# A change to a kernel

A Trainium2 kernel in raw Bass. Each change is traced through the code before it is run; then its result is given, and at the end why.

## The inputs

The reference program's inputs, by name, type and shape:

~~~text
x: float32 [12500, 256]
src: int32 [200000]
dst: int32 [200000]
edge_attr_96: float32 [200000, 96]
L0_gnn_u: float32 [8, 64]
L0_gnn_W1: float32 [608, 1024]
L0_gnn_b1: float32 [1024]
L0_gnn_W2: float32 [1024, 256]
L0_gnn_b2: float32 [256]
L1_gnn_W1: float32 [256, 256]
L1_gnn_att_src1: float32 [4, 64]
L1_gnn_att_dst1: float32 [4, 64]
L1_gnn_b1: float32 [256]
L1_gnn_W2: float32 [256, 256]
L1_gnn_att_src2: float32 [1, 256]
L1_gnn_att_dst2: float32 [1, 256]
L1_gnn_b2: float32 [256]
~~~

## The kernel

This version passes the check below. Parts that the changes do not touch are left out, as marked.

~~~python
import numpy as np
from contextlib import ExitStack, contextmanager
import concourse.bass as bass
from concourse import mybir
F32 = mybir.dt.float32
BF16 = mybir.dt.bfloat16
I32 = mybir.dt.int32
ALU = mybir.AluOpType
ACT = mybir.ActivationFunctionType
AX = mybir.AxisListType
P = 128
XF = 256
# ... lines 13 to 21 left out
        self.NT = -(-nodes // (14 * P)) * 14
# ... lines 23 to 29 left out
def stage(nc, tag):
    used = []
    def sem(name):
        used.append(nc.alloc_semaphore(f"{tag}_{name}"))
# ... lines 34 to 45 left out
def structure(nc, s, io, dr, keep):
    NT, NP, NI, KT, NB, ET, EP = s.NT, s.NP, s.NI, s.KT, s.NB, s.ET, s.EP
    EW = EP // P
    JB = 14
    with stage(nc, "structure") as (c, sem):
# ... lines 51 to 99 left out
        def _(sp):
# ... lines 101 to 108 left out
        def _(g):
# ... lines 110 to 137 left out
        def _(pe):
# ... lines 139 to 146 left out
            pe.transpose(pp[0][0:NT, 0:P], end[:, :], keep["ident"][:, :]).then_inc(t_out, 1)
# ... lines 148 to 150 left out
            pe.transpose(pp[0][:, 0:NT], cntT[:, :], keep["ident"][0:NT, 0:NT])
            for k in range(KT):
                pe.matmul(pp[0][:, 256 + k:257 + k], started[:, k * P:(k + 1) * P], ones_b[0:NT, :],
                          start=True, stop=True, skip_group_check=True)
# ... lines 155 to 160 left out
        def _(a):
# ... lines 162 to 168 left out
        def _(v):
# ... lines 170 to 242 left out
def masks(nc, s, dr, keep):
    NI, KT, NB = s.NI, s.KT, s.NB
    with stage(nc, "masks") as (c, sem):
        sb = lambda n, sh, dt=F32: c.enter_context(nc.sbuf_tensor(n, sh, dt))
        D, Nx, S = keep["D"], keep["Nx"], keep["S"]
# ... lines 248 to 258 left out
        both = sb("both", [1, NI])
# ... lines 260 to 270 left out
        def _(v):
# ... lines 272 to 335 left out
        def _(pe):
            pe.wait_ge(ready, 1)
            for n, (q, k0, w) in enumerate(groups):
                if n >= 3:
                    pe.wait_ge(evac, n - 2)
                for k in range(k0, k0 + w):
                    mm = pe.transpose(pt[n % 3][:, k - k0, :], (isl, srcf)[q][:, k, :], keep["ident"][:, :])
                mm.then_inc(tr, 1)
            pe.wait_ge(ready, 2)
            for m in range(3):
                pe.transpose(pt[3][0:KT, m, :], ends[:, m, :], keep["ident"][:, :])
            pe.transpose(pt[3][0:5, 3, :], ncol[:, :], keep["ident"][:, :]).then_inc(tr, 1)
        @block.sync
        def _(sp):
            sp.wait_ge(ready, 2)
            sp.dma_start(dr["tab"].rearrange("(k p) f -> p k f", p=P),
                         tab[:, :, :, :].rearrange("p k m e -> p k (m e)")).then_inc(stored, 16)
            for q in range(5):
                sp.dma_start(dr["drow"][q].rearrange("(k p) e -> p k e", p=P), drow[:, :, q, :]).then_inc(stored, 16)
            sp.wait_ge(ready, 3)
            sp.dma_start(dr["ends"].rearrange("m (k p) -> k m p", p=P), endsT[:, :, :]).then_inc(stored, 16)
            sp.wait_ge(stored, 32 + 80)
            sp.dma_start(rowt[:, :, :], dr["ends"].unsqueeze(0)).then_inc(seg, 16)
            sp.wait_ge(ready, 4)
            sp.dma_start(dr["rec"].unsqueeze(0), rec[:, :, :]).then_inc(stored, 16)
            sp.wait_ge(stored, 48 + 80)
def node_tiles(nc, eng, s, keep, b):
    return nc.values_load_multi_w_load_instructions(
        keep["jrow"][0:1, bass.ds(b * TB, TB)], engines=(eng.engine,), min_val=0, max_val=s.NT - 1,
        skip_runtime_bounds_check_because="an item's node tile is a count of tiles begun, NT at most")[1]
def over_batches(eng, NB, step):
    step(-1, 1, agg=False)
    with eng.Fori(0, (NB - 2) // 2) as turn:
        for par in (0, 1):
            step(turn, par)
    step((NB - 2) // 2, 0, ahead=False)
    step((NB - 2) // 2, 1, chain=False, ahead=False)
def attention(nc, s, H, keep, dr, table, acc, adt):
    NT, NI, NB = s.NT, s.NI, s.NB
    W = XF + 2 * H
    HT = H * TB
    D = XF // H
    QT = TB // 4
    DP = 8
    G = 4
    DG = 2 if H > 1 else 1
    DEFER = 4
    with stage(nc, f"attention{H}") as (c, sem):
        sb = lambda n, sh, dt=F32: c.enter_context(nc.sbuf_tensor(f"{n}{H}", sh, dt))
        rows = sb("rows_", [P, 2, TB, W])
        onehot = sb("onehot_", [P, 2, TB, P])
        drow = sb("drow_", [P, 2, TB, P], BF16)
        onehotT = sb("onehotT_", [P, TB, P], BF16)
        idx = sb("idx_", [P, 2, TB], I32)
        tab = sb("tab_", [HT, 2, 5, P])
        ad = sb("ad_", [P, TB, H])
        z0 = sb("z0_", [P, TB, H])
        z = sb("z_", [P, H, TB])
        loc = sb("loc_", [HT, P])
        m1 = sb("m1_", [HT, P])
        mx = sb("mx_", [HT, P])
        zm = sb("zm_", [HT, P])
        wt = sb("wt_", [HT, P])
        recs = sb("recs_", [1, 2, 3, H, SLOTS])
        carried = sb("carried_", [1, 2])
        lrow = sb("lrow_", [1, H, SLOTS])
        arow = sb("arow_", [1, H, SLOTS])
        R = sb("R_", [1, H, SLOTS])
        Q = sb("Q_", [1, H, SLOTS])
        cd = sb("cd_", [1, 2, H, TB])
        mf = sb("mf_", [1, H])
        fa = sb("fa_", [1, H])
        fe = sb("fe_", [1, H])
        hot = sb("hot_", [1, 2, P])
        scale = sb("scale_", [P, 2, H])
        pQ = [c.enter_context(nc.psum_tensor(f"pQ{i}{H}", [P, QT, P], F32)) for i in range(2)]
        pA = c.enter_context(nc.psum_tensor(f"pA{H}", [P, 512], F32))
        pS = c.enter_context(nc.psum_tensor(f"pS{H}", [P, 512], F32))
        pG = [c.enter_context(nc.psum_tensor(f"pG{i}{H}", [P, 512], F32)) for i in range(4)]
        pAD = pS[:, 0:3 * HT].rearrange("p (t m h) -> p t m h", m=3, h=H)
        pW = pA[:, 0:2 * HT].rearrange("p (m h t) -> p m h t", m=2, h=H)
# ... lines 417 to 422 stand in the diff
        drow_in = [sem("drow_in0"), sem("drow_in1")]
        tabs_used, near_ready, near_used = sem("tabs_used"), sem("near_ready"), sem("near_used")
        blank = sem("blank")
        ad_ready, z_ready, zT_ready, loc_ready = sem("ad_ready"), sem("z_ready"), sem("zT_ready"), sem("loc_ready")
        edge_ready, cd_ready, fexp_ready, cols_ready = sem("edge_ready"), sem("cd_ready"), sem("fexp_ready"), sem("cols_ready")
        scale_ready, zm_ready, wt_ready, w_rows = sem("scale_ready"), sem("zm_ready"), sem("wt_ready"), sem("w_rows")
        w_copied, max_copied, aggregated = sem("w_copied"), sem("max_copied"), sem("aggregated")
        weighed_dve, weighed_act = sem("weighed_dve"), sem("weighed_act")
        ad_summed = sem("ad_summed")
        added, rescaled, grown, vec = sem("added"), sem("rescaled"), sem("grown"), sem("vec_")
        pool_passed, pe_passed = sem("pool_passed"), sem("pe_passed")
        TAB_DMAS = 16 * (H + 2)
        block = c.enter_context(nc.Block())
        @block.sync
        def _(sp):
            def load(b, par, turn):
                if turn is not None:
                    sp.wait_ge(gath_in[par], turn * 16 * TB + 16 * TB)
                sp.dma_start(idx[:, par, :], keep["src"][:, bass.ds(b * TB, TB)]).then_inc(idx_in[par], 16)
                if turn is not None:
                    sp.wait_ge(near_ready, b * DP - DP)
                sp.dma_start(drow[0:5, par, :, :], dr["drow"][:, bass.ds(b * TB, TB), :]).then_inc(drow_in[par], 16)
                if turn is not None:
                    sp.wait_ge(tabs_used, b - 1)
                for h in range(H):
                    sp.dma_start(tab[h * TB:(h + 1) * TB, par, :, :].rearrange("t m e -> t (m e)"),
                                 dr["tab"][bass.ds(b * TB, TB), :]).then_inc(tabs_in[par], 16)
                rec = dr["rec"][bass.ds(b, 1), :]
                sp.dma_start(recs[:, par, :, :, :],
                             rec[:, 0:3 * SLOTS].rearrange("o (m k) -> o m k", m=3).unsqueeze(2)
                             .to_broadcast([1, 3, H, SLOTS])).then_inc(tabs_in[par], 16)
                sp.dma_start(carried[:, par:par + 1], rec[:, REC - 1:REC]).then_inc(tabs_in[par], 16)
            sp.wait_ge(blank, 1)
            load(0, 0, None)
            load(1, 1, None)
            with sp.Fori(0, (NB - 2) // 2) as turn:
                for par in (0, 1):
                    load(turn * 2 + (2 + par), par, turn)
        @block.gpsimd
        def _(g):
            def gather(par, turn):
                g.wait_ge(idx_in[par], 16 if turn is None else turn * 16 + 32)
                for k in range(TB):
                    if turn is not None:
                        g.wait_ge(aggregated, turn * 2 * TB + (par * TB + k + 1))
                        g.sem_inc(pool_passed, 1)
                    g.indirect_dma_start(
                        out=rows[:, par, k, 0:XF + H], out_offset=None, in_=table,
                        in_offset=bass.IndirectOffsetOnAxis(ap=idx[:, par, k:k + 1], axis=0),
                    ).then_inc(gath_in[par], 16)
            gather(0, None)
            gather(1, None)
            with g.Fori(0, (NB - 2) // 2) as turn:
                for par in (0, 1):
# ... lines 477 to 494 stand in the diff
            def destinations(m, tiles):
                for k in range(TB):
                    if k % QT == 0:
                        pe.wait_ge(near_used, m * DP + (k // QT + 1))
                    mm = pe.matmul(pAD[:, k, :, :].rearrange("p m h -> p (m h)"), onehotT[:, k, :],
                                   adt[:, bass.ds(tiles[k], 1), :, :].rearrange("p o m h -> p (o m h)"),
                                   start=True, stop=True, skip_group_check=True)
                mm.then_inc(ad_ready, 1)
            def aggregate(b, par, ks):
                for k in ks:
                    if k % QT == 0:
                        pe.wait_ge(near_used, b * DP + (QT + k // QT + 1))
                    if k % G == 0 and k < DG * G:
                        pe.wait_ge(weighed_dve, b * DG + (DG + k // G + 1))
                    elif k >= DG * G:
                        pe.wait_ge(weighed_act, b * (TB - DG * G) + (k - DG * G + 1))
                    pe.wait_ge(added, b * TB + (k + 1))
                    pe.matmul(pG[k % 4][:, 0:W], onehot[:, par, k, :], rows[:, par, k, :],
                              start=True, stop=True).then_inc(aggregated, 1)
            def step(turn, par, agg=True, chain=True, ahead=True):
                b, n = turn * 2 + par, turn * 2 + (par + 1)
                if ahead:
                    tiles = node_tiles(nc, pe, s, keep, n + 1)
                if chain:
                    spans(n, 1 - par, 0)
                    spans(n, 1 - par, 1)
# ... lines 521 to 540 stand in the diff
                    pe.transpose(psC[:, 0:1], cd[:, 0, :, :].rearrange("o h t -> o (h t)"), keep["ident"][0:1, 0:1])
                    pe.transpose(psC[:, 1:2], cd[:, 1, :, :].rearrange("o h t -> o (h t)"),
                                 keep["ident"][0:1, 0:1]).then_inc(cols_ready, 1)
                    pe.wait_ge(fexp_ready, n + 1)
                    pe.wait_ge(weighed_dve, n * DG + DG)
                    pe.wait_ge(max_copied, n + 1)
                    pe.sem_inc(pe_passed, 1)
                    pe.matmul(psF, hot[:, 0, :], fe[:, :], start=True, stop=False, skip_group_check=True)
# ... lines 549 to 556 stand in the diff
                    pe.sem_inc(pe_passed, 1)
                    pe.transpose(pW[:, 0, :, :].rearrange("p h t -> p (h t)"), wt[:, :], keep["ident"][0:HT, 0:HT])
                    pe.transpose(pW[:, 1, :, :].rearrange("p h t -> p (h t)"), mx[:, :],
                                 keep["ident"][0:HT, 0:HT]).then_inc(w_rows, 1)
                if ahead:
                    destinations(n + 1, tiles)
            pe.sem_inc(cols_ready, 1)
            pe.sem_inc(w_rows, 1)
            for q in range(4):
                spans_T(0, 0, q, first=True)
            destinations(0, node_tiles(nc, pe, s, keep, 0))
            over_batches(pe, NB, step)
        @block.scalar
        def _(a):
            def hots(n, par, qs):
                for q in qs:
                    a.wait_ge(near_ready, n * DP + (QT + q + 1))
                    a.activation(onehot[:, par, q * QT:(q + 1) * QT, :].rearrange("p k e -> p (k e)"),
                                 pQ[q % 2][:, :, :].rearrange("p k e -> p (k e)"), ACT.Relu).then_inc(near_used, 1)
            def hots_T(m, qs, first=False):
                for q in qs:
                    a.wait_ge(near_ready, m * DP + (q + 1))
                    if q == 0 and not first:
                        a.wait_ge(ad_ready, m)
                    a.activation(onehotT[:, q * QT:(q + 1) * QT, :].rearrange("p k e -> p (k e)"),
                                 pQ[q % 2][:, :, :].rearrange("p k e -> p (k e)"), ACT.Relu).then_inc(near_used, 1)
            def step(n, par, ahead=True):
                a.wait_ge(added, n * TB + (4 - TB) if not isinstance(n, int) or n else 4)
                hots(n, par, range(4))
                if ahead:
                    hots_T(n + 1, (0, 1))
                a.wait_ge(cd_ready, n + 1)
                a.wait_ge(cols_ready, n * 2 + 1)
                a.activation(fe[:, :], fa[:, :], ACT.Exp).then_inc(fexp_ready, 1)
                a.wait_ge(cols_ready, n * 2 + 3)
                a.activation(scale[:, par, :], psF, ACT.Copy).then_inc(scale_ready, 1)
                if ahead:
                    hots_T(n + 1, (2, 3))
                a.wait_ge(zm_ready, n + 1)
                a.wait_ge(w_rows, n + 1)
                a.activation(wt[:, :], zm[:, :], ACT.Exp).then_inc(wt_ready, 1)
                a.wait_ge(w_rows, n + 2)
                a.activation(rows[:, par, :, XF:XF + H], pW[:, 0, :, :].rearrange("p h t -> p t h"),
                             ACT.Copy).then_inc(w_copied, 1)
                a.wait_ge(w_copied, n + 1)
                for k in range(DG * G, TB):
                    for h in range(H):
                        at = rows[:, par, k, h * D:(h + 1) * D]
                        ins = a.activation(at, at, ACT.Copy, scale=rows[:, par, k, XF + h:XF + h + 1])
                    ins.then_inc(weighed_act, 1)
            hots_T(0, range(4), first=True)
            step(0, 0)
            with a.Fori(0, (NB - 2) // 2) as turn:
                step(turn * 2 + 1, 1)
                step(turn * 2 + 2, 0)
            step(NB - 1, 1, ahead=False)
        @block.vector
        def _(v):
            OPS = 12
            def linked(n, between):
                def done(ins, k):
                    ins.then_inc(vec, 1)
                    between()
                    v.wait_ge(vec, n * OPS + (k + 2))
                return done
            def scores(n, par, half, between):
                done = linked(n, between)
                v.wait_ge(ad_ready, n + 1)
                v.tensor_reduce(ad[:, :, :].unsqueeze(3), pAD.rearrange("p t m h -> p t h m"),
                                AX.X, ALU.add).then_inc(ad_summed, 1)
                between()
                v.wait_ge(ad_summed, n + 1)
                v.wait_ge(gath_in[par], half * 16 * TB + 16 * TB)
                done(v.tensor_tensor(z0[:, :, :], rows[:, par, :, XF:XF + H], ad[:, :, :], ALU.add), 1)
                zv = z0[:, :, :].rearrange("p t h -> p h t")
                v.scalar_tensor_tensor(out=z[:, :, :], in0=zv, scalar=0.2, in1=zv,
                                       op0=ALU.mult, op1=ALU.max).then_inc(z_ready, 1)
            def local_maxima(n, par, half, between):
                done = linked(n, between)
                v.wait_ge(tabs_in[par], half * TAB_DMAS + TAB_DMAS)
                v.wait_ge(zT_ready, n + 1)
# ... lines 638 to 675 left out
            def weight(n, par):
                v.wait_ge(w_copied, n + 1)
                v.tensor_tensor(rows[:, par, :, XF + H:W], pW[:, 1, :, :].rearrange("p h t -> p t h"),
# ... lines 679 to 693 left out
            def add(b, par, tiles, k):
# ... lines 695 to 697 left out
                at = acc[:, bass.ds(tiles[k], 1), 0:W].rearrange("p o w -> p (o w)")
                v.tensor_tensor(at, at, pG[k % 4][:, 0:W], ALU.add).then_inc(added, 1)
            def step(turn, par, agg=True, chain=True, ahead=True):
                b, n, npar, half = turn * 2 + par, turn * 2 + (par + 1), 1 - par, turn + par
# ... lines 702 to 731 left out
class At:
    def __init__(self, turn, k, per=2):
        self.turn, self.k, self.per = turn, k, per
        self.n = turn * per + k
        self.par = k % 2
        self.slot = k % per
        self.half = turn + k // per
    def plus(self, d):
        return At(self.turn, self.k + d, self.per)
def steps(eng, first, loop_first, loop_end, end, step, per=2):
    for n in range(first, loop_first):
        step(At(0, n, per), n)
    turns = max(0, (loop_end - loop_first) // per)
    if turns:
        with eng.Fori(0, turns) as turn:
            for k in range(per):
                step(At(turn, loop_first + k, per), None)
    for n in range(loop_first + per * turns, end):
        step(At(0, n, per), n)
def edge_scan(nc, s, io, dr):
# ... lines 752 to 757 left out
    with stage(nc, "edge_scan") as (c, sem):
# ... lines 759 to 765 left out
        ident = c.enter_context(nc.sbuf_tensor("ident_ef", [P, P], F32))
# ... lines 767 to 778 left out
        def _(sp):
# ... lines 780 to 796 left out
        def _(g):
# ... lines 798 to 801 left out
        def _(pe):
            def turn_rows(at, i):
                pe.wait_ge(scanned, at.n * NC + (i + 3))
                pe.sem_inc(passed, 1)
                for r in range(RPC):
                    pe.wait_ge(copied, at.n * (NC * RPC) + (i * RPC + r + 1))
                    pe.sem_inc(passed, 1)
                    for k in range(PT):
                        e0 = i * CH + (r * PT + k) * P
                        for m in range(2):
                            mm = pe.transpose(pR[(i * RPC + r) % 4][:, k, m * EF:(m + 1) * EF],
                                              run[:, at.par, m, e0:e0 + P], ident[0:EF, 0:EF])
# ... lines 814 to 835 left out
        def _(a):
# ... lines 837 to 856 left out
        def _(v):
# ... lines 858 to 872 left out
            v.tensor_scalar(ident[:, :], ident_i[:, :], 0.0, None, ALU.is_equal).then_inc(setup, 1)
# ... lines 874 to 884 left out
def node_mlp(nc, s, io, dr, keep):
    NT, NS = s.NT, s.NT // 2
# ... lines 887 to 892 left out
    with stage(nc, "node_mlp") as (c, sem):
        sb = lambda n, sh, dt=F32: c.enter_context(nc.sbuf_tensor(n, sh, dt))
        pb = lambda n: c.enter_context(nc.psum_tensor(n, [P, 512], F32))
# ... lines 896 to 926 left out
        pHT, pF0, pF1, pM2, pG, pGo = pb("pHT"), pb("pF0"), pb("pF1"), pb("pM2"), pb("pG_"), pb("pGo")
# ... lines 928 to 950 left out
        def all_steps(eng, step, first=-1):
            steps(eng, first, LOOP, LOOP_END, NS + 1, step)
        @block.sync
        def _(sp):
# ... lines 955 to 984 left out
        def _(g):
# ... lines 986 to 998 left out
            all_steps(g, step, first=0)
        @block.tensor
        def _(pe):
            pe.wait_ge(w_in, 16 * 10)
            for k in range(HC):
                mm = pe.matmul(pM1[0][:, k:k + 1], w1u[:, k * P:(k + 1) * P], u0[:, :], start=True, stop=True,
                               skip_group_check=True)
            mm.then_inc(bias_ready, 1)
            pe.wait_ge(ready, 1)
            def step(at, n):
# ... lines 1009 to 1021 left out
                if n is None or n >= 1:
                    for t in range(2):
                        pe.wait_ge(h1_ready, prev.n * 2 + (t + 1))
                        pe.wait_ge(gt_copied, prev.n * 2 + (t + 1))
                        for i in range(2):
                            mm = pe.transpose(pG[:, i * P:(i + 1) * P], h1[:, t, i * P:(i + 1) * P], keep["ident"][:, :])
# ... lines 1028 to 1033 left out
                if n is None or n + 1 < NS:
# ... lines 1035 to 1038 left out
                    for t in range(2):
                        for i in range(2):
                            pe.transpose(pHT[:, i * N2 + t * P:i * N2 + (t + 1) * P],
                                         hrow[:, nxt.par, t, i * P:(i + 1) * P], keep["ident"][:, :])
                        for i in range(3):
                            out = (pF0, pF0, pF1)[i][0:EF, (i % 2) * N2 + t * P:(i % 2) * N2 + (t + 1) * P]
                            mm = pe.transpose(out, feat[:, nxt.par, t, i * EF:(i + 1) * EF], keep["ident"][:, :])
                    mm.then_inc(t_ready, 1)
                if mlp:
                    pe.wait_ge(m1_copied, at.n * HC + (HC + 2))
                    pe.wait_ge(x1_ready, at.n + 1)
                    for t in range(2):
                        for k in range(HC):
                            mm = pe.matmul(pM2[:, t * XF:(t + 1) * XF], hid[:, at.par, k, t * P:(t + 1) * P], w2[:, k, :],
                                           start=(k == 0), stop=(k == HC - 1), skip_group_check=True)
# ... lines 1054 to 1056 left out
        def _(a):
# ... lines 1058 to 1093 left out
        def _(v):
# ... lines 1095 to 1143 left out
            def step(at, n):
# ... lines 1145 to 1158 left out
                if back:
                    for t in range(2):
                        v.wait_ge(gt_ready, prev.n * 2 + (t + 1))
                        v.tensor_copy(h1T[:, t, :, :].rearrange("p i n -> p (i n)"), pG[:, 0:N2]).then_inc(gt_copied, 1)
# ... lines 1163 to 1167 left out
                        v.tensor_copy(keep["als"][:, bass.ds(prev.n * 2 + t, 1), :].rearrange("p o h -> p (o h)"),
# ... lines 1169 to 1180 left out
def open_layer(nc, s, H, keep, adt):
    NT = s.NT
    with stage(nc, f"open_layer{H}") as (c, sem):
# ... lines 1184 to 1187 left out
        def _(v):
# ... lines 1189 to 1195 left out
def close_layer(nc, s, H, io, dr, keep, acc, last):
    NT = s.NT
# ... lines 1198 to 1202 left out
    with stage(nc, f"close_layer{H}") as (c, sem):
        sb = lambda n, sh, dt=F32: c.enter_context(nc.sbuf_tensor(f"{n}_cl{H}", sh, dt))
        pb = lambda n: c.enter_context(nc.psum_tensor(f"{n}_cl{H}", [P, 512], F32))
# ... lines 1206 to 1244 left out
        def _(sp):
# ... lines 1246 to 1272 left out
        def _(g):
# ... lines 1274 to 1291 left out
        def _(pe):
            def step(at, n):
# ... lines 1294 to 1297 left out
                for i in range(2):
                    mm = pe.transpose(pT[prev.par][:, i * P:(i + 1) * P], h2[:, prev.par, i * P:(i + 1) * P],
                                      keep["ident"][:, :])
# ... lines 1301 to 1311 left out
        def _(a):
# ... lines 1313 to 1315 left out
            def step(at, n):
# ... lines 1317 to 1322 left out
                if n is None or n >= 2:
# ... lines 1324 to 1327 left out
                    for name, col in (("als", XF), ("ald", XF + 1)):
# ... lines 1329 to 1341 left out
        def _(v):
            chain = Chain(v, vec)
            cnt = keep["cnt"]
            als, ald = keep["als"][:, :, 0:H], keep["ald"][:, :, 0:H]
# ... lines 1346 to 1348 left out
            chain(v.tensor_tensor(es[:, :, :], als, ald, ALU.add))
# ... lines 1350 to 1398 left out
def setup(nc, s, keep):
    with stage(nc, "setup") as (c, sem):
# ... lines 1401 to 1405 left out
        def _(g):
# ... lines 1407 to 1411 left out
        def _(v):
            v.wait_ge(filled, 3)
            v.tensor_scalar(keep["ident"][:, :], diag[:, :], 0.0, None, ALU.is_equal).then_inc(filled, 1)
# ... lines 1415 to 1417 left out
def clear(nc, acc, NT):
    with stage(nc, "clear") as (c, sem):
# ... lines 1420 to 1422 left out
        def _(g):
# ... lines 1424 to 1426 left out
        def _(v):
            v.memset(acc[:, NT // 2:NT, :], 0.0).then_inc(high, 1)
            v.wait_ge(high, 1)
def gnn_layer_then_gat(nc, s, io):
# ... lines 1431 to 1436 left out
    with ExitStack() as c:
        sb = lambda n, sh, dt=F32: c.enter_context(nc.sbuf_tensor(n, sh, dt))
        keep = dict(ident=sb("k_ident", [P, P]), ident_b=sb("k_ident_b", [P, P], BF16), iota=sb("k_iota", [P, P], BF16), ones=sb("k_ones", [P, 16]),
# ... lines 1440 to 1442 left out
                    als=sb("k_als", [P, s.NT, H1]), ald=sb("k_ald", [P, s.NT, H1]),
# ... lines 1444 to 1486 left out
~~~

## The check

Each version is built for the chip and then run in the instruction-level simulator with its race detector on. The run must end, and the outputs must be finite and agree with the reference within bounds. A version can fail by a data race, a semaphore race, a deadlock, NaN or inf, wrong values, a read of memory that it has not written, or a refusal by the build. The simulator fills memory that was never written with NaN and refuses most reads of bytes that still belong to an earlier tile.

## Change 1, to the kernel above

~~~diff
--- before.py
+++ after.py
@@ -417,6 +417,7 @@
         psF = pA[:, 400:400 + H]
         psZ, psE, psC = pS[0:HT, 0:P], pS[0:1, P:P + 2 * HT], pS[0:HT, 300:302]
         fwd, zt = pS[0:HT, 0:P], pS[0:HT, 384:384 + P]
+        spare = keep["als"][:, :, :].rearrange("p t h -> p (t h)")
         gath_in = [sem("gath_in0"), sem("gath_in1")]
         idx_in = [sem("idx_in0"), sem("idx_in1")]
         tabs_in = [sem("tabs_in0"), sem("tabs_in1")]
@@ -477,18 +478,24 @@
                     gather(par, turn)
         @block.tensor
         def _(pe):
-            def spans(n, par, q):
+            def busy(q, times):
+                for _ in range(times):
+                    pe.matmul(pQ[q % 2][:, :, :].rearrange("p k e -> p (k e)")[:, 0:s.NT * 4], keep["ident"][:, :], spare,
+                              start=True, stop=True, skip_group_check=True)
+            def spans(n, par, q, idle=0):
                 i = n * DP + (QT + q)
                 pe.wait_ge(near_used, i - 1)
+                busy(q, idle)
                 for k in range(q * QT, (q + 1) * QT):
                     mm = pe.matmul(pQ[q % 2][:, k - q * QT, :], drow[:, par, k, :], keep["nrow"][:, :],
                                    start=True, stop=True, skip_group_check=True)
                 mm.then_inc(near_ready, 1)
-            def spans_T(m, par, q, at=None, first=False):
+            def spans_T(m, par, q, at=None, first=False, idle=0):
                 if q == 0:
                     pe.wait_ge(drow_in[par], 16 if first else at * 16 + 32)
                 if not first or q >= 2:
                     pe.wait_ge(near_used, m * DP + (q - 1))
+                busy(q, idle)
                 pe.matmul(pQ[q % 2][:, :, :].rearrange("p k e -> p (k e)"), keep["nrow"][:, :],
                           drow[:, par, q * QT:(q + 1) * QT, :].rearrange("p k e -> p (k e)"),
                           start=True, stop=True).then_inc(near_ready, 1)
@@ -521,20 +528,20 @@
                 if agg:
                     aggregate(b, par, range(TB))
                 if chain:
+                    spans(n, 1 - par, 2, 2)
+                    spans(n, 1 - par, 3)
                     pe.wait_ge(z_ready, n + 1)
                     pe.sem_inc(pe_passed, 1)
                     pe.transpose(psZ, z[:, :, :].rearrange("p h t -> p (h t)"),
                                  keep["ident"][:, :]).then_inc(zT_ready, 1)
-                    spans(n, 1 - par, 2)
-                    spans(n, 1 - par, 3)
                     pe.wait_ge(loc_ready, n + 1)
                     pe.sem_inc(pe_passed, 1)
                     pe.transpose(psE[:, 0:HT], loc[:, 0:1], keep["ident"][0:HT, 0:HT])
                     pe.transpose(psE[:, HT:2 * HT], loc[:, P - 1:P],
                                  keep["ident"][0:HT, 0:HT]).then_inc(edge_ready, 1)
                 if ahead:
-                    spans_T(n + 1, par, 0, turn)
-                    spans_T(n + 1, par, 1)
+                    spans_T(n + 1, par, 0, turn, idle=1)
+                    spans_T(n + 1, par, 1, idle=1)
                 if chain:
                     pe.wait_ge(cd_ready, n + 1)
                     pe.sem_inc(pe_passed, 1)
@@ -549,8 +556,8 @@
                     pe.matmul(psF, hot[:, 1, :], keep["ones"][0:1, 0:H], start=False, stop=True,
                               skip_group_check=True).then_inc(cols_ready, 1)
                 if ahead:
-                    spans_T(n + 1, par, 2)
-                    spans_T(n + 1, par, 3)
+                    spans_T(n + 1, par, 2, idle=1)
+                    spans_T(n + 1, par, 3, idle=1)
                 if chain:
                     pe.wait_ge(wt_ready, n + 1)
                     pe.wait_ge(scale_ready, n + 1)
~~~

### Trace

1. The diff, hunk by hunk.
 - Hunk 1 adds `spare`, a view of `keep["als"]` as [P, NT*H1], F32 in SBUF. It allocates nothing.
 - Hunk 2 adds `busy(q, times)`: matmuls with `keep["ident"]` stationary and `spare` moving, into columns 0 to NT*4 of `pQ[q % 2]`. `spans` and `spans_T` get `idle`, with the `busy` call after their waits.
 - Hunk 3 moves `spans(n, 1 - par, 2)` and `spans(n, 1 - par, 3)` above the `z_ready` wait and the psZ transpose. The first gets two extra matmuls, and `spans_T` quarters 0 and 1 get one each.
 - Hunk 4 gives `spans_T` quarters 2 and 3 one each.
 - No semaphore increment is added or removed.

2. Are the new operands legal? `ident` is `sb("k_ident", [P, P])` and `als` is `sb("k_als", [P, s.NT, H1])`, both F32 by the default of `sb`. So both matmul inputs are fp32 in SBUF with K = 128, and the output is fp32 in PSUM. The output width is NT*4 and the moving width is NT*H1, so they agree if H1 is 4. H1's definition is left out. The layout bounds it with TB = 16: psE ends at P + 2*HT and psC starts at column 300, which gives HT below 86 and H at most 5. `D = XF // H` with 256 columns then fits H = 4, with HT = 64. The text `s.NT * 4` is consistent with that.

3. Does the output stay in one bank? Attention allocates 2 pQ, pA, pS and 4 pG, which is 8 tensors for 8 banks. With QT = 4 each pQ is 4*128*4 = 2048 bytes, one bank. The width NT*4 must be at most 512, so NT at most 128. Structure uses `keep["ident"][0:NT, 0:NT]` and `pp[0][0:NT, 0:P]`, which bound NT by 128. NT is a multiple of 14, so 126 at most, or 504 columns. The rearranged pQ view has 512 columns, so the slice is in bounds.

4. Who writes the bytes of `spare` before the first read? node_mlp has `v.tensor_copy(keep["als"][:, bass.ds(prev.n * 2 + t, 1), :]...`, with t in 0, 1 over NS = NT // 2 steps. That covers tiles 0 to NT-1 and all H1 columns before the first layer's attention. close_layer's vector code also reads `als[:, :, 0:H]` over every tile, so unwritten tiles would already have spoilt the passing version. For the single-head layer, columns that close_layer does not rewrite keep finite older values. No printed line of attention writes `als`; the writers stand in other stages. The body of `stage` is left out, but each stage's Block precedes the next one, and `als` already passes from node_mlp to close_layer over that boundary.

5. Can `busy` overwrite a pQ that ScalarE still reads? Number the near items as i = n*8 + 0..3 for `spans_T` and n*8 + 4..7 for `spans`; the bank is i % 2. Item i may start when item i-2 has been read, so `near_used` must be at least i-1.
 - `spans(n, ., 2)`: i = 8n+6, wait 8n+5. For n = 0 that is 5, so item 4 has been read. For n = 7 it is 61, so item 60 has been read.
 - `spans_T(m, ., 0)`: item 8m, wait 8m-1. For m = 1 that is 7, so item 6 has been read. Quarter 3 waits for 8m+2, so item 8m+1 has been read.
 - The four `first=True` calls keep idle = 0, so the missing waits of quarters 0 and 1 do not matter.
`busy` follows `pe.wait_ge(near_used, ...)` in both functions. ScalarE's `.then_inc(near_used, 1)` sits on the activation that reads the bank, so it fires when that read completes. There is no collision in the PSUM bank.

6. Do the spare products leak into the result? In `spans`, four matmuls with `start=True` cover 4*128 = 512 columns; in `spans_T` one covers all 512. The Trainium skill's PSUM page states that a `first_mm` matmul overwrites its output whatever the bits were, and that PSUM writes land in issue order because MATMULs start and complete in program order. `busy` is issued before the real matmuls on the same engine, and its own start=True only clears bits that they clear again. No row-tile hazard arises: `ident` and `drow[:, par, k, :]` both span 128 partitions. `near_ready` is attached only to the last real matmul, so ScalarE sees only final data.

7. Does `busy` disturb another group? pQ has no accumulating group open, since every pQ matmul has start and stop True. psF, the pair with `start=False`, lives in pA, a separate bank. This closes at once.

8. Does the move alter counts or the order of items? `near_ready` increments still go spans 0, 1, 2, 3, then spans_T 0 to 3. ScalarE waits n*8+5..8, then (n+1)*8+1..4, in that order. The sync load's `near_ready` at b*8-8 still means that both passes over the earlier batch are finished.

9. Can the moved waits deadlock? `spans` 2 now waits for 8n+5 before the psZ transpose, on which VectorE's `local_maxima` depends through `zT_ready`. ScalarE must therefore reach hots(n, 0) without anything downstream of zT_ready(n).
 - Its step begins with `added` at n*16-12, then hots. `near_ready` 8n+5 comes from spans 0, issued before aggregate.
 - For n of at least 1, PE has finished issuing aggregate(n-1), whose k = 15 waited for `added` at (n-1)*16+16, above (n-1)*16+4. The condition is already met.
 - ScalarE's earlier step n-1 ends with weighed_act for batch n-1. aggregate k = 15 waited for weighed_act at b*(16-8)+8 when H > 1, so that step has ended. For H = 1 it is b*12+12, with the same result.
So the cycle is absent for n of at least 1. Spans 3 waits for 8n+6, hots(n, 1), fed by spans 1, also issued earlier.

10. The first trip, `step(-1, 1, agg=False)`: b = -1, n = 0, and no aggregate. spans 2 waits for 5, and hots(0, 0) waits for `added` at 4. aggregate(0) at k = 0 waits for `added` at 1 with no tile yet summed, so there is a starting bump of 4 on `added`. Where VectorE makes it is in left-out lines. If it came only after `local_maxima(0)`, PE would stop at spans 2. Before the change, spans 2 also preceded the psE transposes, so the bump had to come before VectorE needed `edge_ready`. A bump before the first `scores` fits its role as an opening credit, like PE's `pe.sem_inc(cols_ready, 1)`. The printed lines show no such late bump. ScalarE's preceding hots_T(0) needs only `near_ready` 1 to 4, already issued.

11. Does the psZ transpose lose a guard? It still follows `z_ready`, which follows the reduction of pAD in pS. The moved spans touch pQ, `drow`, `nrow` and, through `busy`, `ident` and `spare` only. `drow` for batch n was awaited in `spans_T(n, ., 0)` by `drow_in`. The psE transposes keep `loc_ready`, and the `pe_passed` increments keep their number and order.

12. The last trips: `step((NB - 2) // 2, 0, ahead=False)` runs spans 2 with idle 2 for n = NB-1 and no `spans_T`. ScalarE's `step(NB - 1, 1, ahead=False)` consumes all four. The final step has chain=False and issues no spans. Producers and consumers match.

13. Weighing: no fault was found. The riskiest new access is the `busy` write into pQ, closed by `pe.wait_ge(near_used, i - 1)` above it and by the start=True matmuls that cover all 512 columns after it. What remains is the unseen value of H1 and the place of the opening bump on `added`. The added work looks meant to keep PE's clock up while leaving the result unchanged. The forecast is a pass.

Verdict before the run: it passes the check (chance of passing: 86 in 100).

### Result

The version passed the check. It also gave the right result on a Trainium2 chip.

## Why change 1 passed

A near version failed with a data race:

~~~text
PsumBankConflict: PSUM bank conflict (core 0): DVE READ(pG34) and the earlier PE WRITE(pG34) both use PSUM bank 7, partitions 0-31, and nothing orders them: the earlier instruction is PE instruction #7323 and engine DVE is only synchronized with PE instructions through #7314.
Prior Instruction I-6082 :  PE Matmult out=[dt.float32@pG34_set+264:[[512, 128], [1, 248]]] in=[dt.float32@k_als_set:[[392, 128], [1, 248]], dt.float32@k_ident_set:[[128, 128], [1, 128]]] start_tensor_calc=True stop_tensor_calc=True tile_size=(128, 128) tile_position=(0, 0) 
[cut]
~~~

From that version to this one (the hunks that bear on the fault; 3 others are left out):

~~~diff
--- before.py
+++ after.py
@@ -479,16 +479,22 @@
         @block.tensor
         def _(pe):
-            def spans(n, par, q):
+            def busy(q, times):
+                for _ in range(times):
+                    pe.matmul(pQ[q % 2][:, :, :].rearrange("p k e -> p (k e)")[:, 0:s.NT * 4], keep["ident"][:, :], spare,
+                              start=True, stop=True, skip_group_check=True)
+            def spans(n, par, q, idle=0):
                 i = n * DP + (QT + q)
                 pe.wait_ge(near_used, i - 1)
+                busy(q, idle)
                 for k in range(q * QT, (q + 1) * QT):
                     mm = pe.matmul(pQ[q % 2][:, k - q * QT, :], drow[:, par, k, :], keep["nrow"][:, :],
                                    start=True, stop=True, skip_group_check=True)
                 mm.then_inc(near_ready, 1)
-            def spans_T(m, par, q, at=None, first=False):
+            def spans_T(m, par, q, at=None, first=False, idle=0):
                 if q == 0:
                     pe.wait_ge(drow_in[par], 16 if first else at * 16 + 32)
                 if not first or q >= 2:
                     pe.wait_ge(near_used, m * DP + (q - 1))
+                busy(q, idle)
                 pe.matmul(pQ[q % 2][:, :, :].rearrange("p k e -> p (k e)"), keep["nrow"][:, :],
                           drow[:, par, q * QT:(q + 1) * QT, :].rearrange("p k e -> p (k e)"),
@@ -513,7 +519,4 @@
                     pe.matmul(pG[k % 4][:, 0:W], onehot[:, par, k, :], rows[:, par, k, :],
                               start=True, stop=True).then_inc(aggregated, 1)
-            def busy(times):
-                for _ in range(times):
-                    pe.matmul(pG[3][:, W:512], keep["ident"][:, :], spare, start=True, stop=True, skip_group_check=True)
             def step(turn, par, agg=True, chain=True, ahead=True):
                 b, n = turn * 2 + par, turn * 2 + (par + 1)
@@ -526,12 +529,10 @@
                     aggregate(b, par, range(TB))
                 if chain:
-                    busy(2)
+                    spans(n, 1 - par, 2, 2)
+                    spans(n, 1 - par, 3)
                     pe.wait_ge(z_ready, n + 1)
                     pe.sem_inc(pe_passed, 1)
                     pe.transpose(psZ, z[:, :, :].rearrange("p h t -> p (h t)"),
                                  keep["ident"][:, :]).then_inc(zT_ready, 1)
-                    spans(n, 1 - par, 2)
-                    spans(n, 1 - par, 3)
-                    busy(1)
                     pe.wait_ge(loc_ready, n + 1)
                     pe.sem_inc(pe_passed, 1)
~~~

The added products could most easily have broken a PSUM bank that another engine is still reading. In `spans`, `busy(q, idle)` stands after `pe.wait_ge(near_used, i - 1)`, and in `spans_T` after the matching wait. ScalarE increments `near_used` on the very activation that reads `pQ[q % 2]`, so the bank's last read has finished. ScalarE's next read waits for `near_ready`, which sits on the last real matmul, after the spare ones. The real matmuls use `start=True` over all 512 columns, so nothing of the spare product remains.

The near version wrote `pG[3][:, W:512]` in `busy(1)` after `spans(n, 1 - par, 3)`, with no wait for VectorE's last read of that bank. VectorE's `add` reads `pG[k % 4][:, 0:W]`, and the bank's last tile may still be in that read. The message shows it: the PE write `pG34_set+264` is 248 columns wide, the DVE read is of `pG34`, and DVE is synchronized only through PE #7314, while the write is #7323. Disjoint columns do not help. The deciding rule comes from the Trainium skill's PSUM page and agrees with the message: two engines must be ordered by bank and quadrant, not by address. By that page the near version would risk `PSUM_COLLISION` on a chip; this is not run.

The trace in hindsight. Step 5 decided it: 8n+5 and 8m-1 recount correctly, and the wait precedes `busy`. Step 6 closed the leftover data.

False words: step 2 has "HT below 86", but 128 + 2*HT may reach 300, so HT is at most 86. Step 7 has "the pair with `start=False`"; only the second of the two psF matmuls has it.

TB = 16 in steps 2 and 9, and the QT = 4 that rests on it in step 3, are not printed. H1 = 4 in step 2 was inferred, since its definition is left out; the message's `k_als` row of 392 elements fits H1 = 4 with NT = 98, below the 512 limit. Step 10 rested on an unseen opening increment of `added`; the pass settles that the moved spans do not deadlock in the run.

To carry over. When filler matmuls are added to keep TensorE busy, check that their PSUM bank is one whose last reader on another engine has already been awaited; unused columns of a bank still being read are not safe.
